# A change to a kernel

A Trainium2 kernel in Tile for eight cores. Each change is traced through the code before it is run; then its result is given, and at the end why.

## The reference

~~~python
import numpy as np
import jax
import jax.numpy as jnp
def _softmax(x, axis=-1):
    return jax.nn.softmax(x, axis=axis)
def _gelu(x):
    return jax.nn.gelu(x, approximate=True)
def _silu(x):
    return jax.nn.silu(x)
def _sigmoid(x):
    return jax.nn.sigmoid(x)
def _layernorm(x, axis=-1, eps=1e-05):
    m = jnp.mean(x, axis=axis, keepdims=True)
    v = jnp.var(x, axis=axis, keepdims=True)
    return (x - m) / jnp.sqrt(v + eps)
def _scatter_add(tgt, idx, src, axis=0):
    return tgt.at[idx].add(src)
def _segment_sum(src, seg, n):
    return jax.ops.segment_sum(src, seg, n)
kernel_name = 'mk_xattn_ffn_d1_seqx_r4_a539ad'
def setup_float32(seed: int=0):
    np.random.seed(seed)
    _w = jnp.asarray
    def _rec_inputs():
        import jax
        import jax.numpy as jnp
        _rk = jax.random.key(0)
        x = 0.0003765 + 1 * jax.random.normal(jax.random.fold_in(_rk, 1), (8, 256, 512), jnp.float32)
        _lenS = 256 - jax.random.randint(jax.random.fold_in(_rk, 7), (8,), 0, max(1, 256 // 4) + 1, jnp.int32)
        _lenS2 = 256 - jax.random.randint(jax.random.fold_in(_rk, 8), (8,), 0, max(1, 256 // 4) + 1, jnp.int32)
        _ctx_2048P = jax.random.normal(jax.random.fold_in(_rk, 11), (8, 16, 512), jnp.float32)
        _ctx_2048c = jax.random.dirichlet(jax.random.fold_in(_rk, 511), 0.3 * jnp.ones((16,), jnp.float32), (8, 256))
        _ctx_2048t = jnp.einsum('bsk,bkd->bsd', _ctx_2048c, _ctx_2048P)
        _ctx_2048t = _ctx_2048t * jax.lax.rsqrt(jnp.mean(jnp.square(_ctx_2048t)) + 1e-12) * 0.953939
        ctx_2048 = -0.000292821 + 1.00034 * (_ctx_2048t + 0.3 * jax.random.normal(jax.random.fold_in(_rk, 611), (8, 256, 512), jnp.float32))
        return (x, ctx_2048)
    x, ctx_2048 = _rec_inputs()
    def _L0_xattn_setup():
        import jax, jax.numpy as jnp
        import numpy as np
        key = jax.random.key(0)
        k1, k2, k3, k4, k5 = jax.random.split(key, 5)
        B, D_MODEL, L = (2, 256, 512)
        HEAD_DIM = 8
        H = D_MODEL // HEAD_DIM
        return {'k': jax.random.normal(k1, (B, D_MODEL, L), dtype=jnp.float32), 'v': jax.random.normal(k2, (B, D_MODEL, L), dtype=jnp.float32), 'q': jax.random.normal(k3, (B, D_MODEL, L), dtype=jnp.float32), 'ssm_kernel': jax.random.normal(k4, (H, L), dtype=jnp.float32), 'D': jax.random.normal(k5, (H,), dtype=jnp.float32), 'head_dim': HEAD_DIM}
    _L0_xattn_all = _L0_xattn_setup()
    _L0_xattn_in = {k: v for k, v in _L0_xattn_all.items() if k in ('ssm_kernel', 'D')}
    del _L0_xattn_all
    def _L0_ffn_setup():
        import jax, jax.numpy as jnp
        import numpy as np
        HIDDEN = 512
        INTER = 2048
        BATCH, LOCAL_SEQ = (2, 1024)
        key = jax.random.key(0)
        k1, k2, k3 = jax.random.split(key, 3)
        h_shard = jax.random.normal(k1, (BATCH, LOCAL_SEQ, HIDDEN), dtype=jnp.float32)
        w_gate_up = jax.random.normal(k2, (2 * INTER, HIDDEN), dtype=jnp.float32) * 0.02
        w_down = jax.random.normal(k3, (HIDDEN, INTER), dtype=jnp.float32) * 0.02
        return {'h_shard': h_shard, 'w_gate_up': w_gate_up, 'w_down': w_down}
    _L0_ffn_all = _L0_ffn_setup()
    _L0_ffn_in = {k: v for k, v in _L0_ffn_all.items() if k in ('w_gate_up', 'w_down')}
    del _L0_ffn_all
    return {'x': x, 'ctx_2048': ctx_2048, 'L0_xattn_ssm_kernel': _L0_xattn_in['ssm_kernel'], 'L0_xattn_D': _L0_xattn_in['D'], 'L0_ffn_w_gate_up': _L0_ffn_in['w_gate_up'], 'L0_ffn_w_down': _L0_ffn_in['w_down']}
def reference_float32(x, ctx_2048, L0_xattn_ssm_kernel, L0_xattn_D, L0_ffn_w_gate_up, L0_ffn_w_down):
    import jax
    import jax.numpy as jnp
    def _L0_xattn_ref(k, v, q, ssm_kernel, D, head_dim):
        import jax, jax.numpy as jnp
        import numpy as np
        B, HD, L = k.shape
        H = HD // head_dim
        fft_size = 2 * L
        k_ = k.reshape(B, H, head_dim, L)
        v_ = v.reshape(B, H, head_dim, L)
        q_ = q.reshape(B, H, head_dim, L)
        kv = jnp.einsum('bhil,bhjl->bijhl', k_, v_)
        kv_f = jnp.fft.rfft(kv, n=fft_size)
        kernel_f = jnp.fft.rfft(ssm_kernel, n=fft_size)
        y = jnp.fft.irfft(kv_f * kernel_f, n=fft_size)[..., :L]
        out = y + kv * D[None, None, None, :, None]
        out = jnp.einsum('bijhl,bhil->bjhl', out, q_)
        out = jnp.transpose(out, (0, 2, 1, 3)).reshape(B, H * head_dim, L)
        return out.astype(k.dtype)
    def _L0_ffn_ref(h_shard, w_gate_up, w_down):
        import jax, jax.numpy as jnp
        import numpy as np
        HIDDEN = 512
        INTER = 2048
        BATCH, LOCAL_SEQ = (2, 1024)
        batch, local_seq, hidden = h_shard.shape
        gate_up = jnp.einsum('bsh,oh->bso', h_shard, w_gate_up)
        gate, up = jnp.split(gate_up, 2, axis=-1)
        h = jax.nn.silu(gate) * up
        out = jnp.einsum('bsi,hi->bsh', h, w_down)
        return out
    x = x + _L0_xattn_ref(ctx_2048, ctx_2048, _layernorm(x, axis=-1), L0_xattn_ssm_kernel, L0_xattn_D, 8)
    x = x + _L0_ffn_ref(_layernorm(x, axis=-1), L0_ffn_w_gate_up, L0_ffn_w_down)
    return x
_drawn_inputs = setup_float32
def setup_float32(seed=0):
    import zlib
    import numpy as np
    out = dict(_drawn_inputs(seed))
    spreads = {}
    factors = {'L0_ffn_w_gate_up': 8.0, 'L0_ffn_w_down': 8.0}
    for name, (base, spread) in spreads.items():
        noise = np.random.default_rng([zlib.crc32(name.encode()), seed]).standard_normal(out[name].shape)
        drawn = base * np.exp(spread * noise) if base else spread * noise
        out[name] = jnp.asarray(drawn.astype(out[name].dtype))
    for name, factor in factors.items():
        out[name] = (out[name] * factor).astype(out[name].dtype)
    return out
def setup_inputs():
    return {k: jnp.asarray(v).astype(jnp.bfloat16) for k, v in setup_float32(0).items()}
def reference(**inputs):
    out = reference_float32(**{k: v.astype(jnp.float32) for k, v in inputs.items()})
    return jax.tree.map(lambda v: v.astype(jnp.bfloat16), out)
~~~

## The kernel

This version passes the check below.

~~~python
import concourse.bass as bass
from concourse import mybir
from concourse.masks import make_identity
BF16 = mybir.dt.bfloat16
F32 = mybir.dt.float32
ALU = mybir.AluOpType
ACTF = mybir.ActivationFunctionType
EPS = 1e-5
GROUPS = [list(range(8))]
def input_shard_spec():
    ax = ("core_a", "core_b", "hbm")
    return {
        "x": (None, ax, None),
        "ctx_2048": (None, ax, None),
        "L0_xattn_ssm_kernel": (ax, None),
        "L0_xattn_D": (ax,),
        "L0_ffn_w_gate_up": (ax, None),
        "L0_ffn_w_down": (None, ax),
    }
def raw(ap, offset, dims):
    return bass.AP(tensor=ap.tensor, offset=ap.offset + offset, ap=[list(ap.ap[0])] + dims)
def kernel(tc, ins, outs):
    nc = tc.nc
    out = outs[0]
    x = ins["x"][:, :, :].rearrange("(t b) q l -> t q b l", t=2)
    ctx = ins["ctx_2048"][:, :, :].rearrange("(t b) q l -> t q b l", t=2)
    sk, dd = ins["L0_xattn_ssm_kernel"], ins["L0_xattn_D"]
    wgu = ins["L0_ffn_w_gate_up"][:, :].rearrange("(c p) h -> c p h", p=128)
    wd = ins["L0_ffn_w_down"][:, :].rearrange("(c p) i -> p c i", p=128)
    with tc.sbuf_pool(name="sbuf", bufs=1) as sb, tc.psum_pool(name="psum", bufs=1) as ps, \
            tc.tile_pool(name="dram", bufs=1, space=bass.MemoryType.DRAM) as dr:
        def tile(name, shape, dt=BF16, **kw):
            return sb.tile(shape, dt, name=name, **kw)
        def bank(name, shape, dt, tag, bufs):
            return ps.tile(shape, dt, name=name, tag=tag, bufs=bufs)
        ident = tile("ident", [128, 128])
        ctx_sb = [tile(f"ctx{t}", [128, 512]) for t in range(2)]
        x_sb = [tile(f"x{t}", [128, 512]) for t in range(2)]
        wg_sb = [tile(f"wg{c}", [128, 512]) for c in range(4)]
        wd_sb = tile("wd_sb", [128, 4, 256])
        d_bc = tile("d_bc", [128, 4])
        zero = tile("zero", [128, 512])
        pad = dr.tile([4, 256], BF16, name="pad")
        toepA = tile("toepA", [128, 4, 384])
        toep0 = tile("toep0", [128, 4, 128])
        mhalf = tile("mhalf", [128, 1], F32)
        scr = tile("scr", [128, 1])
        nc.vector.memset(zero[:], 0.0)
        nc.scalar.dma_start(out=pad[:, 0:128], in_=zero[0:4, 0:128])
        nc.sync.dma_start(out=pad[:, 128:256], in_=sk[:, 0:128])
        nc.sync.dma_start(out=ctx_sb[0][:], in_=ctx[0])
        nc.sync.dma_start(out=x_sb[0][:], in_=x[0])
        ska = sk[:]
        nc.sync.dma_start(out=toepA[:], in_=bass.AP(tensor=ska.tensor, offset=ska.offset + 1,
                                                    ap=[[1, 128], [512, 4], [1, 384]]))
        nc.scalar.dma_start(out=d_bc[:], in_=bass.AP(tensor=dd[:].tensor, offset=dd[:].offset, ap=[[0, 128], [1, 4]]))
        nc.scalar.activation(scr[:], zero[:, 0:1], ACTF.Silu)
        nc.sync.dma_start(out=wg_sb[0][:], in_=wgu[0])
        pa = pad[:]
        nc.sync.dma_start(out=toep0[:], in_=bass.AP(tensor=pa.tensor, offset=pa.offset + 1,
                                                    ap=[[1, 128], [256, 4], [1, 128]]))
        nc.sync.dma_start(out=ctx_sb[1][:], in_=ctx[1])
        for c in range(1, 4):
            nc.sync.dma_start(out=wg_sb[c][:], in_=wgu[c])
        nc.sync.dma_start(out=x_sb[1][:], in_=x[1])
        nc.sync.dma_start(out=wd_sb[:], in_=wd)
        make_identity(nc, ident[:])
        nc.gpsimd.memset(mhalf[:], -0.5)
        wp = bank("wp", [128, 512], F32, "yp", 3)
        for _ in range(6):
            nc.tensor.matmul(wp[:], zero[:, 0:128], zero[:], start=True, stop=True)
        wgT = [tile(f"wgT{c}", [128, 4, 128]) for c in range(4)]
        wdT = tile("wdT", [128, 2, 512])
        wgA = [tile(f"wgA{c}", [128, 8, 512]) for c in range(4)]
        wdA = tile("wdA", [128, 8, 1024])
        cols = [(0, 0, 512), (1, 0, 256), (1, 256, 256)]
        every = [tile(f"every{k}", [128, 8, n]) for k, (_, _, n) in enumerate(cols)]
        fin = [tile(f"fin{k}", [128, n]) for k, (_, _, n) in enumerate(cols)]
        k2 = [tile(f"k2_{t}", [128, 16, 64]) for t in range(2)]
        q2 = [tile(f"q2_{t}", [128, 16, 64]) for t in range(2)]
        kv = [tile(f"kv_{t}", [128, 16, 144]) for t in range(2)]
        x2 = [tile(f"x2_{t}", [128, 512], F32) for t in range(2)]
        xnT = [tile(f"xnT_{t}", [128, 4, 128]) for t in range(2)]
        hT = [tile(f"hT_{t}", [128, 16, 128]) for t in range(2)]
        with tc.collective(replica_groups=GROUPS, sems=8,
                           shared_outs=[a[:] for a in wgA] + [wdA[:]] + [e[:] for e in every]) as cc:
            def broadcast(k, dst, src):
                inc = cc.remote_dma_broadcast_einops(dst, src, remote_sem=cc.sems[k], repeat="R p f -> S p R f")
                cc.wait_inc(cc.sems[k], inc, acquire=[dst])
            def transpose4(src):
                pt = bank("pt", [128, 4, 128], BF16, "mix", 3)
                for b in range(4):
                    nc.tensor.transpose(pt[:, b, :], src(b), ident[:])
                return pt
            def rstd(stats, tag):
                mv = tile(f"mv{tag}", [128, 2], F32)
                ve = tile(f"ve{tag}", [128, 1], F32)
                rs = tile(f"rs{tag}", [128, 1], F32)
                nc.vector.bn_aggr(out=mv[:], in_=stats)
                nc.vector.tensor_scalar(out=ve[:], in0=mv[:, 1:2], scalar1=EPS, scalar2=None, op0=ALU.add)
                nc.gpsimd.tensor_tensor(out=rs[:], in0=ve[:], in1=mhalf[:], op=ALU.pow)
                return mv, rs
            def keys(t):
                cr = tile(f"cr{t}", [128, 4, 128])
                src = raw(ctx_sb[t][:], 127, [[128, 4], [-1, 128]])
                (nc.gpsimd if t else nc.vector).tensor_copy(out=cr[:], in_=src)
                pt = transpose4(lambda b: cr[:, b, :])
                v = pt[:].rearrange("p a (h e) -> p (a h) e", h=4)
                kk = k2[t]
                nc.vector.tensor_copy(out=kk[:, :, 0:32], in_=v)
                nc.scalar.copy(out=kk[:, :, 32:48], in_=v[:, :, 0:16])
                nc.scalar.activation(kv[t][:, :, 0:32], kk[:, :, 0:32], ACTF.Square)
                for d in range(1, 5):
                    n = 32 if d < 4 else 16
                    eng = nc.gpsimd if d == 4 or (t and d == 3) else nc.vector
                    eng.tensor_mul(out=kv[t][:, :, d * 32:d * 32 + n], in0=kk[:, :, 0:n], in1=kk[:, :, d * 4:d * 4 + n])
            def queries(t):
                st = tile(f"sta{t}", [128, 6], F32)
                nc.vector.bn_stats(out=st[:], in_=x_sb[t][:])
                mv, rs = rstd(st[:], f"a{t}")
                qn = tile(f"qn{t}", [128, 512])
                nc.vector.tensor_scalar(out=qn[:], in0=x_sb[t][:], scalar1=mv[:, 0:1], scalar2=rs[:],
                                        op0=ALU.subtract, op1=ALU.mult)
                pt = transpose4(lambda b: qn[:, b * 128:(b + 1) * 128])
                v = pt[:].rearrange("p a (h e) -> p (a h) e", h=4)
                nc.scalar.copy(out=q2[t][:, :, 0:32], in_=v)
                (nc.scalar.copy if t else nc.vector.tensor_copy)(out=q2[t][:, :, 32:64], in_=v)
            def weights_gu(c):
                pt = transpose4(lambda b: wg_sb[c][:, b * 128:(b + 1) * 128])
                nc.scalar.copy(out=wgT[c][:], in_=pt[:])
                broadcast(c, wgA[c][:], wgT[c][:].rearrange("p a b -> p (a b)"))
            def weights_down():
                for i in range(2):
                    pt = transpose4(lambda b: wd_sb[:, b, i * 128:(i + 1) * 128])
                    nc.scalar.copy(out=wdT[:, i], in_=pt[:].rearrange("p a b -> p (a b)"))
                broadcast(4, wdA[:], wdT[:].rearrange("p a b -> p (a b)"))
            def conv(t, lb, ys, y4):
                for hp in range(2):
                    yp = bank("yp", [128, 2, 144], F32, "yp", 3)
                    for hh in range(2):
                        h = hp * 2 + hh
                        for s in range(lb + 1):
                            w = toep0[:, h, :] if s == lb else toepA[:, h, (lb - s - 1) * 128:(lb - s) * 128]
                            nc.tensor.matmul(yp[:, hh, :], w, kv[t][:, s * 4 + h, :], start=(s == 0), stop=(s == lb))
                    hs = slice(2 * hp, 2 * hp + 2)
                    v = yp[:, :, 0:128].rearrange("p h (d e) -> p h d e", d=4)
                    nc.scalar.copy(out=ys[:, hs, :, 16:48], in_=v)
                    nc.scalar.copy(out=ys[:, hs, 1:4, 4:16], in_=v[:, :, 1:4, 20:32])
                    nc.scalar.copy(out=y4[:, hs, :], in_=yp[:, :, 128:144])
            def mix(t, lb, acc):
                ys = tile("ys", [128, 4, 4, 48], tag="ys", bufs=3)
                y4 = tile("y4", [128, 4, 16], tag="y4", bufs=3)
                conv(t, lb, ys, y4)
                pr = tile("pr", [128, 8, 128], tag="pr", bufs=3)
                q, y, z, p = q2[t][:, lb * 4:lb * 4 + 4, :], ys[:], y4[:], pr[:]
                nc.vector.tensor_mul(out=raw(p, 0, [[128, 4], [32, 4], [1, 32]]),
                                     in0=raw(q, 32, [[-4, 4], [64, 4], [1, 32]]),
                                     in1=raw(y, 16, [[44, 4], [192, 4], [1, 32]]))
                nc.vector.tensor_mul(out=raw(p, 640, [[128, 3], [32, 4], [1, 32]]),
                                     in0=raw(q, 4, [[4, 3], [64, 4], [1, 32]]),
                                     in1=raw(y, 64, [[48, 3], [192, 4], [1, 32]]))
                nc.vector.tensor_mul(out=raw(p, 512, [[32, 4], [16, 2], [1, 16]]),
                                     in0=raw(q, 16, [[64, 4], [16, 2], [1, 16]]),
                                     in1=raw(z, 0, [[16, 4], [0, 2], [1, 16]]))
                col = (lb % 2) * 128
                for m in range(8):
                    nc.tensor.matmul(acc[:, col:col + 128], pr[:, m, :], ident[:], start=False,
                                     stop=(m == 7), skip_group_check=True)
            def attention(t, after=lambda step: None):
                st = tile(f"stb{t}", [128, 2, 6], F32)
                accs = []
                for half in range(2):
                    acc = bank("acc", [128, 256], F32, "acc", 2)
                    accs.append(acc)
                    nc.tensor.matmul(acc[:], ident[:], x_sb[t][:, half * 256:(half + 1) * 256], start=True, stop=False,
                                     skip_group_check=True)
                    for lb in (2 * half, 2 * half + 1):
                        mix(t, lb, acc)
                        after(lb)
                    nc.vector.bn_stats(out=st[:, half, :], in_=acc[:])
                mv, rs = rstd(st[:], f"b{t}")
                nm = tile(f"nm{t}", [128, 1], F32)
                nc.vector.scalar_tensor_tensor(out=nm[:], in0=mv[:, 0:1], scalar=-1.0, in1=rs[:], op0=ALU.mult, op1=ALU.mult)
                xn = tile(f"xn{t}", [128, 512])
                nc.vector.tensor_scalar(out=xn[:, 0:256], in0=accs[0][:], scalar1=mv[:, 0:1], scalar2=rs[:],
                                        op0=ALU.subtract, op1=ALU.mult)
                nc.scalar.activation(xn[:, 256:512], accs[1][:], ACTF.Identity, bias=nm[:], scale=rs[:])
                pt = transpose4(lambda b: xn[:, b * 128:(b + 1) * 128])
                nc.scalar.copy(out=xnT[t][:, 0:2], in_=pt[:, 0:2])
                nc.vector.tensor_copy(out=xnT[t][:, 2:4], in_=pt[:, 2:4])
                for half in range(2):
                    nc.scalar.copy(out=x2[t][:, half * 256:(half + 1) * 256], in_=accs[half][:])
            def gate_up(t, c, gp):
                gu = bank("gu", [128, 2, 2, 128], F32, "mix", 3)
                for j in range(2):
                    for u in range(2):
                        for hb in range(4):
                            nc.tensor.matmul(gu[:, u, j, :], wgA[c][:, 2 * gp + j + 4 * u, hb * 128:(hb + 1) * 128],
                                             xnT[t][:, hb, :], start=(hb == 0), stop=(hb == 3))
                sg = tile("sg", [128, 2, 128], tag="sg", bufs=3)
                nc.scalar.activation(sg[:], gu[:, 0], ACTF.Silu)
                s = c * 4 + gp * 2
                nc.vector.tensor_mul(out=hT[t][:, s:s + 2, :], in0=sg[:], in1=gu[:, 1])
            def down(k):
                t, lo, n = cols[k]
                dn = bank("dn", [128, n], F32, "acc", 2)
                for s in range(16):
                    ib = (s % 4) * 4 + s // 4
                    o = (ib % 2) * 512 + lo
                    nc.tensor.matmul(dn[:], hT[t][:, s, :], wdA[:, ib // 2, o:o + n], start=(s == 0), stop=(s == 15))
                nc.vector.tensor_add(out=fin[k][:], in0=dn[:], in1=x2[t][:, lo:lo + n])
                broadcast(5 + k, every[k][:], fin[k][:])
                dst = out[t * 4:t * 4 + 4, :, lo:lo + n].rearrange("b (r q) l -> q b r l", r=8)
                nc.sync.dma_start(out=dst, in_=every[k][:])
            keys(0)
            queries(0)
            dI = tile("dI", [128, 4, 128])
            d_f = tile("d_f", [128, 4], F32)
            nc.gpsimd.tensor_copy(out=d_f[:], in_=d_bc[:])
            flip = raw(ident[:], 127, [[-1, 128]])
            for h in range(4):
                nc.gpsimd.tensor_scalar(out=dI[:, h, :], in0=flip, scalar1=d_f[:, h:h + 1], scalar2=None, op0=ALU.mult)
            nc.vector.tensor_add(out=toep0[:], in0=toep0[:], in1=dI[:])
            weights_gu(0)
            attention(0)
            for c in range(1, 4):
                weights_gu(c)
            weights_down()
            keys(1)
            queries(1)
            order = [(c, gp) for c in range(4) for gp in range(2)]
            it = iter(order)
            def filler(lb):
                for _ in range(2):
                    gate_up(0, *next(it))
            attention(1, filler)
            for c, gp in it:
                gate_up(0, c, gp)
            down(0)
            for c, gp in order:
                gate_up(1, c, gp)
            down(1)
            down(2)
~~~

## The check

Each version is built for the chip and then run in the instruction-level simulator with its race detector on. The run must end, and the outputs must be finite and agree with the reference within bounds. A version can fail by a data race, a semaphore race, a deadlock, NaN or inf, wrong values, a read of memory that it has not written, or a refusal by the build. The simulator fills memory that was never written with NaN and refuses most reads of bytes that still belong to an earlier tile. Tile gives a tile its slot at its first write; tiles of one tag take their slots in the order in which the code first writes them, while other ready work may be reordered; a deadlock over slots is found when the kernel is built.

## Change 1, to the kernel above

~~~diff
--- before.py
+++ after.py
@@ -27,7 +27,8 @@
     sk, dd = ins["L0_xattn_ssm_kernel"], ins["L0_xattn_D"]
     wgu = ins["L0_ffn_w_gate_up"][:, :].rearrange("(c p) h -> c p h", p=128)
     wd = ins["L0_ffn_w_down"][:, :].rearrange("(c p) i -> p c i", p=128)
-    with tc.sbuf_pool(name="sbuf", bufs=1) as sb, tc.psum_pool(name="psum", bufs=1) as ps, \
+    E = mybir.EngineType
+    with tc.manual_schedule(engines={E.PE, E.Activation, E.DVE, E.Pool, E.SP}), tc.sbuf_pool(name="sbuf", bufs=1) as sb, tc.psum_pool(name="psum", bufs=1) as ps, \
             tc.tile_pool(name="dram", bufs=1, space=bass.MemoryType.DRAM) as dr:
         def tile(name, shape, dt=BF16, **kw):
             return sb.tile(shape, dt, name=name, **kw)
@@ -45,27 +46,30 @@
         toep0 = tile("toep0", [128, 4, 128])
         mhalf = tile("mhalf", [128, 1], F32)
         scr = tile("scr", [128, 1])
+        z4 = tile("z4", [4, 128])
+        nc.vector.memset(z4[:], 0.0)
         nc.vector.memset(zero[:], 0.0)
-        nc.scalar.dma_start(out=pad[:, 0:128], in_=zero[0:4, 0:128])
+        nc.scalar.dma_start(out=pad[:, 0:128], in_=z4[:])
+        nc.sync.dma_start(out=ctx_sb[0][:], in_=ctx[0])
         nc.sync.dma_start(out=pad[:, 128:256], in_=sk[:, 0:128])
-        nc.sync.dma_start(out=ctx_sb[0][:], in_=ctx[0])
         nc.sync.dma_start(out=x_sb[0][:], in_=x[0])
         ska = sk[:]
         nc.sync.dma_start(out=toepA[:], in_=bass.AP(tensor=ska.tensor, offset=ska.offset + 1,
                                                     ap=[[1, 128], [512, 4], [1, 384]]))
-        nc.scalar.dma_start(out=d_bc[:], in_=bass.AP(tensor=dd[:].tensor, offset=dd[:].offset, ap=[[0, 128], [1, 4]]))
-        nc.scalar.activation(scr[:], zero[:, 0:1], ACTF.Silu)
         nc.sync.dma_start(out=wg_sb[0][:], in_=wgu[0])
         pa = pad[:]
         nc.sync.dma_start(out=toep0[:], in_=bass.AP(tensor=pa.tensor, offset=pa.offset + 1,
                                                     ap=[[1, 128], [256, 4], [1, 128]]))
         nc.sync.dma_start(out=ctx_sb[1][:], in_=ctx[1])
-        for c in range(1, 4):
+        nc.sync.dma_start(out=wg_sb[1][:], in_=wgu[1])
+        nc.sync.dma_start(out=x_sb[1][:], in_=x[1])
+        for c in range(2, 4):
             nc.sync.dma_start(out=wg_sb[c][:], in_=wgu[c])
-        nc.sync.dma_start(out=x_sb[1][:], in_=x[1])
         nc.sync.dma_start(out=wd_sb[:], in_=wd)
+        nc.scalar.activation(scr[:], zero[:, 0:1], ACTF.Silu)
         make_identity(nc, ident[:])
         nc.gpsimd.memset(mhalf[:], -0.5)
+        nc.gpsimd.dma_start(out=d_bc[:], in_=bass.AP(tensor=dd[:].tensor, offset=dd[:].offset, ap=[[0, 128], [1, 4]]))
         wp = bank("wp", [128, 512], F32, "yp", 3)
         for _ in range(6):
             nc.tensor.matmul(wp[:], zero[:, 0:128], zero[:], start=True, stop=True)
@@ -100,107 +104,138 @@
                 nc.vector.tensor_scalar(out=ve[:], in0=mv[:, 1:2], scalar1=EPS, scalar2=None, op0=ALU.add)
                 nc.gpsimd.tensor_tensor(out=rs[:], in0=ve[:], in1=mhalf[:], op=ALU.pow)
                 return mv, rs
-            def keys(t):
-                cr = tile(f"cr{t}", [128, 4, 128])
-                src = raw(ctx_sb[t][:], 127, [[128, 4], [-1, 128]])
-                (nc.gpsimd if t else nc.vector).tensor_copy(out=cr[:], in_=src)
-                pt = transpose4(lambda b: cr[:, b, :])
-                v = pt[:].rearrange("p a (h e) -> p (a h) e", h=4)
-                kk = k2[t]
-                nc.vector.tensor_copy(out=kk[:, :, 0:32], in_=v)
-                nc.scalar.copy(out=kk[:, :, 32:48], in_=v[:, :, 0:16])
-                nc.scalar.activation(kv[t][:, :, 0:32], kk[:, :, 0:32], ACTF.Square)
-                for d in range(1, 5):
-                    n = 32 if d < 4 else 16
-                    eng = nc.gpsimd if d == 4 or (t and d == 3) else nc.vector
-                    eng.tensor_mul(out=kv[t][:, :, d * 32:d * 32 + n], in0=kk[:, :, 0:n], in1=kk[:, :, d * 4:d * 4 + n])
-            def queries(t):
+            V, A, G = nc.vector, nc.scalar, nc.gpsimd
+            S = {}
+            def k_rev(t, eng):
+                S["cr", t] = tile(f"cr{t}", [128, 4, 128])
+                eng.tensor_copy(out=S["cr", t][:], in_=raw(ctx_sb[t][:], 127, [[128, 4], [-1, 128]]))
+            def k_tr(t):
+                pt = transpose4(lambda b: S["cr", t][:, b, :])
+                S["k", t] = pt[:].rearrange("p a (h e) -> p (a h) e", h=4)
+            def k_main(t):
+                V.tensor_copy(out=k2[t][:, :, 0:32], in_=S["k", t])
+            def k_dup(t):
+                A.copy(out=k2[t][:, :, 32:48], in_=S["k", t][:, :, 0:16])
+            def k_sq(t):
+                A.activation(kv[t][:, :, 0:32], k2[t][:, :, 0:32], ACTF.Square)
+            def k_mul(t, d, eng):
+                n = 32 if d < 4 else 16
+                eng.tensor_mul(out=kv[t][:, :, d * 32:d * 32 + n], in0=k2[t][:, :, 0:n], in1=k2[t][:, :, d * 4:d * 4 + n])
+            def q_stats(t):
                 st = tile(f"sta{t}", [128, 6], F32)
-                nc.vector.bn_stats(out=st[:], in_=x_sb[t][:])
-                mv, rs = rstd(st[:], f"a{t}")
-                qn = tile(f"qn{t}", [128, 512])
-                nc.vector.tensor_scalar(out=qn[:], in0=x_sb[t][:], scalar1=mv[:, 0:1], scalar2=rs[:],
-                                        op0=ALU.subtract, op1=ALU.mult)
-                pt = transpose4(lambda b: qn[:, b * 128:(b + 1) * 128])
-                v = pt[:].rearrange("p a (h e) -> p (a h) e", h=4)
-                nc.scalar.copy(out=q2[t][:, :, 0:32], in_=v)
-                (nc.scalar.copy if t else nc.vector.tensor_copy)(out=q2[t][:, :, 32:64], in_=v)
-            def weights_gu(c):
-                pt = transpose4(lambda b: wg_sb[c][:, b * 128:(b + 1) * 128])
-                nc.scalar.copy(out=wgT[c][:], in_=pt[:])
+                V.bn_stats(out=st[:], in_=x_sb[t][:])
+                S["q", t] = rstd(st[:], f"a{t}")
+            def q_norm(t):
+                mv, rs = S["q", t]
+                S["qn", t] = tile(f"qn{t}", [128, 512])
+                V.tensor_scalar(out=S["qn", t][:], in0=x_sb[t][:], scalar1=mv[:, 0:1], scalar2=rs[:],
+                                op0=ALU.subtract, op1=ALU.mult)
+            def q_tr(t):
+                pt = transpose4(lambda b: S["qn", t][:, b * 128:(b + 1) * 128])
+                S["qt", t] = pt[:].rearrange("p a (h e) -> p (a h) e", h=4)
+            def q_copy(t, half, copy):
+                copy(out=q2[t][:, :, half * 32:half * 32 + 32], in_=S["qt", t])
+            def w_tr(c):
+                S["w", c] = transpose4(lambda b: wg_sb[c][:, b * 128:(b + 1) * 128])
+            def w_send(c):
+                A.copy(out=wgT[c][:], in_=S["w", c][:])
                 broadcast(c, wgA[c][:], wgT[c][:].rearrange("p a b -> p (a b)"))
-            def weights_down():
-                for i in range(2):
-                    pt = transpose4(lambda b: wd_sb[:, b, i * 128:(i + 1) * 128])
-                    nc.scalar.copy(out=wdT[:, i], in_=pt[:].rearrange("p a b -> p (a b)"))
+            def wd_tr(i):
+                S["wd", i] = transpose4(lambda b: wd_sb[:, b, i * 128:(i + 1) * 128])
+            def wd_copy(i):
+                A.copy(out=wdT[:, i], in_=S["wd", i][:].rearrange("p a b -> p (a b)"))
+            def wd_send():
                 broadcast(4, wdA[:], wdT[:].rearrange("p a b -> p (a b)"))
-            def conv(t, lb, ys, y4):
+            def toep_diag():
+                dI = tile("dI", [128, 4, 128])
+                d3 = raw(d_bc[:], 0, [[1, 4], [0, 128]])
+                V.tensor_mul(out=dI[:], in0=raw(ident[:], 127, [[0, 4], [-1, 128]]), in1=d3)
+                S["dI"] = dI
+            def toep_add():
+                V.tensor_add(out=toep0[:], in0=toep0[:], in1=S["dI"][:])
+            def conv(t, lb, part):
+                if part != 1:
+                    S["yp", t, lb] = []
                 for hp in range(2):
-                    yp = bank("yp", [128, 2, 144], F32, "yp", 3)
+                    if part != 1:
+                        S["yp", t, lb].append(bank("yp", [128, 2, 144], F32, "yp", 3))
+                    yp = S["yp", t, lb][hp]
                     for hh in range(2):
                         h = hp * 2 + hh
                         for s in range(lb + 1):
+                            if (s == lb and part == 0) or (s < lb and part == 1):
+                                continue
                             w = toep0[:, h, :] if s == lb else toepA[:, h, (lb - s - 1) * 128:(lb - s) * 128]
-                            nc.tensor.matmul(yp[:, hh, :], w, kv[t][:, s * 4 + h, :], start=(s == 0), stop=(s == lb))
+                            nc.tensor.matmul(yp[:, hh, :], w, kv[t][:, s * 4 + h, :], start=(hh == 0 and s == 0), stop=(s == lb),
+                                             skip_group_check=True)
+            def evac(t, lb):
+                ys = tile("ys", [128, 4, 4, 48], tag="ys", bufs=3)
+                y4 = tile("y4", [128, 4, 16], tag="y4", bufs=3)
+                S["y", t, lb] = ys, y4
+                for hp in range(2):
+                    yp = S["yp", t, lb][hp]
                     hs = slice(2 * hp, 2 * hp + 2)
                     v = yp[:, :, 0:128].rearrange("p h (d e) -> p h d e", d=4)
-                    nc.scalar.copy(out=ys[:, hs, :, 16:48], in_=v)
-                    nc.scalar.copy(out=ys[:, hs, 1:4, 4:16], in_=v[:, :, 1:4, 20:32])
-                    nc.scalar.copy(out=y4[:, hs, :], in_=yp[:, :, 128:144])
-            def mix(t, lb, acc):
-                ys = tile("ys", [128, 4, 4, 48], tag="ys", bufs=3)
-                y4 = tile("y4", [128, 4, 16], tag="y4", bufs=3)
-                conv(t, lb, ys, y4)
+                    A.copy(out=ys[:, hs, :, 16:48], in_=v)
+                    A.copy(out=ys[:, hs, 1:4, 4:16], in_=v[:, :, 1:4, 20:32])
+                    A.copy(out=y4[:, hs, :], in_=yp[:, :, 128:144])
+            def prod(t, lb):
+                ys, y4 = S["y", t, lb]
                 pr = tile("pr", [128, 8, 128], tag="pr", bufs=3)
+                S["pr", t, lb] = pr
                 q, y, z, p = q2[t][:, lb * 4:lb * 4 + 4, :], ys[:], y4[:], pr[:]
-                nc.vector.tensor_mul(out=raw(p, 0, [[128, 4], [32, 4], [1, 32]]),
-                                     in0=raw(q, 32, [[-4, 4], [64, 4], [1, 32]]),
-                                     in1=raw(y, 16, [[44, 4], [192, 4], [1, 32]]))
-                nc.vector.tensor_mul(out=raw(p, 640, [[128, 3], [32, 4], [1, 32]]),
-                                     in0=raw(q, 4, [[4, 3], [64, 4], [1, 32]]),
-                                     in1=raw(y, 64, [[48, 3], [192, 4], [1, 32]]))
-                nc.vector.tensor_mul(out=raw(p, 512, [[32, 4], [16, 2], [1, 16]]),
-                                     in0=raw(q, 16, [[64, 4], [16, 2], [1, 16]]),
-                                     in1=raw(z, 0, [[16, 4], [0, 2], [1, 16]]))
-                col = (lb % 2) * 128
+                V.tensor_mul(out=raw(p, 0, [[128, 4], [32, 4], [1, 32]]),
+                             in0=raw(q, 32, [[-4, 4], [64, 4], [1, 32]]),
+                             in1=raw(y, 16, [[44, 4], [192, 4], [1, 32]]))
+                V.tensor_mul(out=raw(p, 640, [[128, 3], [32, 4], [1, 32]]),
+                             in0=raw(q, 4, [[4, 3], [64, 4], [1, 32]]),
+                             in1=raw(y, 64, [[48, 3], [192, 4], [1, 32]]))
+                V.tensor_mul(out=raw(p, 512, [[32, 4], [16, 2], [1, 16]]),
+                             in0=raw(q, 16, [[64, 4], [16, 2], [1, 16]]),
+                             in1=raw(z, 0, [[16, 4], [0, 2], [1, 16]]))
+            def acc_x(t, half):
+                S["acc", t, half] = bank("acc", [128, 256], F32, "acc", 2)
+                nc.tensor.matmul(S["acc", t, half][:], ident[:], x_sb[t][:, half * 256:(half + 1) * 256],
+                                 start=True, stop=False, skip_group_check=True)
+            def red(t, lb):
+                acc, col = S["acc", t, lb // 2], (lb % 2) * 128
                 for m in range(8):
-                    nc.tensor.matmul(acc[:, col:col + 128], pr[:, m, :], ident[:], start=False,
+                    nc.tensor.matmul(acc[:, col:col + 128], S["pr", t, lb][:, m, :], ident[:], start=False,
                                      stop=(m == 7), skip_group_check=True)
-            def attention(t, after=lambda step: None):
-                st = tile(f"stb{t}", [128, 2, 6], F32)
-                accs = []
+            def n_stats(t, half):
+                if ("st", t) not in S:
+                    S["st", t] = tile(f"stb{t}", [128, 2, 6], F32)
+                V.bn_stats(out=S["st", t][:, half, :], in_=S["acc", t, half][:])
+            def n_rstd(t):
+                S["n", t] = rstd(S["st", t][:], f"b{t}")
+            def n_norm(t):
+                mv, rs = S["n", t]
+                nm = tile(f"nm{t}", [128, 1], F32)
+                xn = tile(f"xn{t}", [128, 512])
+                S["xn", t] = xn
+                V.scalar_tensor_tensor(out=nm[:], in0=mv[:, 0:1], scalar=-1.0, in1=rs[:], op0=ALU.mult, op1=ALU.mult)
+                A.activation(xn[:, 256:512], S["acc", t, 1][:], ACTF.Identity, bias=nm[:], scale=rs[:])
+                V.tensor_scalar(out=xn[:, 0:256], in0=S["acc", t, 0][:], scalar1=mv[:, 0:1], scalar2=rs[:],
+                                op0=ALU.subtract, op1=ALU.mult)
+            def n_tr(t):
+                pt = transpose4(lambda b: S["xn", t][:, b * 128:(b + 1) * 128])
+                A.copy(out=xnT[t][:, 0:2], in_=pt[:, 0:2])
+                V.tensor_copy(out=xnT[t][:, 2:4], in_=pt[:, 2:4])
+            def n_keep(t):
                 for half in range(2):
-                    acc = bank("acc", [128, 256], F32, "acc", 2)
-                    accs.append(acc)
-                    nc.tensor.matmul(acc[:], ident[:], x_sb[t][:, half * 256:(half + 1) * 256], start=True, stop=False,
-                                     skip_group_check=True)
-                    for lb in (2 * half, 2 * half + 1):
-                        mix(t, lb, acc)
-                        after(lb)
-                    nc.vector.bn_stats(out=st[:, half, :], in_=acc[:])
-                mv, rs = rstd(st[:], f"b{t}")
-                nm = tile(f"nm{t}", [128, 1], F32)
-                nc.vector.scalar_tensor_tensor(out=nm[:], in0=mv[:, 0:1], scalar=-1.0, in1=rs[:], op0=ALU.mult, op1=ALU.mult)
-                xn = tile(f"xn{t}", [128, 512])
-                nc.vector.tensor_scalar(out=xn[:, 0:256], in0=accs[0][:], scalar1=mv[:, 0:1], scalar2=rs[:],
-                                        op0=ALU.subtract, op1=ALU.mult)
-                nc.scalar.activation(xn[:, 256:512], accs[1][:], ACTF.Identity, bias=nm[:], scale=rs[:])
-                pt = transpose4(lambda b: xn[:, b * 128:(b + 1) * 128])
-                nc.scalar.copy(out=xnT[t][:, 0:2], in_=pt[:, 0:2])
-                nc.vector.tensor_copy(out=xnT[t][:, 2:4], in_=pt[:, 2:4])
-                for half in range(2):
-                    nc.scalar.copy(out=x2[t][:, half * 256:(half + 1) * 256], in_=accs[half][:])
-            def gate_up(t, c, gp):
+                    A.copy(out=x2[t][:, half * 256:(half + 1) * 256], in_=S["acc", t, half][:])
+            def gate_up(t, g):
+                c, gp = g // 2, g % 2
                 gu = bank("gu", [128, 2, 2, 128], F32, "mix", 3)
-                for j in range(2):
-                    for u in range(2):
+                for u in range(2):
+                    for j in range(2):
                         for hb in range(4):
                             nc.tensor.matmul(gu[:, u, j, :], wgA[c][:, 2 * gp + j + 4 * u, hb * 128:(hb + 1) * 128],
                                              xnT[t][:, hb, :], start=(hb == 0), stop=(hb == 3))
                 sg = tile("sg", [128, 2, 128], tag="sg", bufs=3)
-                nc.scalar.activation(sg[:], gu[:, 0], ACTF.Silu)
+                A.activation(sg[:], gu[:, 0], ACTF.Silu)
                 s = c * 4 + gp * 2
-                nc.vector.tensor_mul(out=hT[t][:, s:s + 2, :], in0=sg[:], in1=gu[:, 1])
+                V.tensor_mul(out=hT[t][:, s:s + 2, :], in0=sg[:], in1=gu[:, 1])
             def down(k):
                 t, lo, n = cols[k]
                 dn = bank("dn", [128, n], F32, "acc", 2)
@@ -208,36 +243,112 @@
                     ib = (s % 4) * 4 + s // 4
                     o = (ib % 2) * 512 + lo
                     nc.tensor.matmul(dn[:], hT[t][:, s, :], wdA[:, ib // 2, o:o + n], start=(s == 0), stop=(s == 15))
-                nc.vector.tensor_add(out=fin[k][:], in0=dn[:], in1=x2[t][:, lo:lo + n])
+                V.tensor_add(out=fin[k][:], in0=dn[:], in1=x2[t][:, lo:lo + n])
                 broadcast(5 + k, every[k][:], fin[k][:])
                 dst = out[t * 4:t * 4 + 4, :, lo:lo + n].rearrange("b (r q) l -> q b r l", r=8)
                 nc.sync.dma_start(out=dst, in_=every[k][:])
-            keys(0)
-            queries(0)
-            dI = tile("dI", [128, 4, 128])
-            d_f = tile("d_f", [128, 4], F32)
-            nc.gpsimd.tensor_copy(out=d_f[:], in_=d_bc[:])
-            flip = raw(ident[:], 127, [[-1, 128]])
-            for h in range(4):
-                nc.gpsimd.tensor_scalar(out=dI[:, h, :], in0=flip, scalar1=d_f[:, h:h + 1], scalar2=None, op0=ALU.mult)
-            nc.vector.tensor_add(out=toep0[:], in0=toep0[:], in1=dI[:])
-            weights_gu(0)
-            attention(0)
-            for c in range(1, 4):
-                weights_gu(c)
-            weights_down()
-            keys(1)
-            queries(1)
-            order = [(c, gp) for c in range(4) for gp in range(2)]
-            it = iter(order)
-            def filler(lb):
-                for _ in range(2):
-                    gate_up(0, *next(it))
-            attention(1, filler)
-            for c, gp in it:
-                gate_up(0, c, gp)
+            k_rev(0, V)
+            k_tr(0)
+            k_main(0)
+            k_dup(0)
+            k_sq(0)
+            k_mul(0, 4, G)
+            q_stats(0)
+            k_mul(0, 1, V)
+            toep_diag()
+            k_mul(0, 2, V)
+            k_mul(0, 3, V)
+            w_tr(0)
+            conv(0, 3, 0)
+            q_norm(0)
+            w_send(0)
+            toep_add()
+            q_tr(0)
+            conv(0, 3, 1)
+            q_copy(0, 0, V.tensor_copy)
+            q_copy(0, 1, V.tensor_copy)
+            acc_x(0, 1)
+            acc_x(0, 0)
+            k_rev(1, G)
+            evac(0, 3)
+            conv(0, 2, 2)
+            prod(0, 3)
+            evac(0, 2)
+            k_tr(1)
+            conv(0, 1, 2)
+            red(0, 3)
+            k_main(1)
+            prod(0, 2)
+            evac(0, 1)
+            conv(0, 0, 2)
+            red(0, 2)
+            prod(0, 1)
+            k_mul(1, 4, G)
+            n_stats(0, 1)
+            evac(0, 0)
+            k_dup(1)
+            red(0, 1)
+            w_tr(1)
+            w_send(1)
+            prod(0, 0)
+            k_sq(1)
+            red(0, 0)
+            k_mul(1, 1, V)
+            n_stats(0, 0)
+            n_rstd(0)
+            k_mul(1, 3, G)
+            k_mul(1, 2, V)
+            q_stats(1)
+            n_norm(0)
+            w_tr(2)
+            n_tr(0)
+            n_keep(0)
+            w_send(2)
+            gate_up(0, 0)
+            w_tr(3)
+            w_send(3)
+            gate_up(0, 1)
+            conv(1, 3, 2)
+            evac(1, 3)
+            q_norm(1)
+            q_tr(1)
+            q_copy(1, 0, A.copy)
+            q_copy(1, 1, A.copy)
+            acc_x(1, 1)
+            acc_x(1, 0)
+            gate_up(0, 2)
+            prod(1, 3)
+            conv(1, 2, 2)
+            evac(1, 2)
+            gate_up(0, 3)
+            prod(1, 2)
+            conv(1, 1, 2)
+            evac(1, 1)
+            red(1, 3)
+            gate_up(0, 4)
+            prod(1, 1)
+            conv(1, 0, 2)
+            evac(1, 0)
+            red(1, 2)
+            n_stats(1, 1)
+            gate_up(0, 5)
+            prod(1, 0)
+            red(1, 1)
+            red(1, 0)
+            n_stats(1, 0)
+            n_rstd(1)
+            wd_tr(0)
+            wd_copy(0)
+            wd_tr(1)
+            wd_copy(1)
+            wd_send()
+            gate_up(0, 6)
+            n_norm(1)
+            gate_up(0, 7)
+            n_tr(1)
+            n_keep(1)
             down(0)
-            for c, gp in order:
-                gate_up(1, c, gp)
+            for g in range(8):
+                gate_up(1, g)
             down(1)
             down(2)
~~~

### Trace

1. Hunks, in order.
 - The pools open under `tc.manual_schedule(engines=...)`, naming PE, Activation, DVE, Pool and SP.
 - New tile `z4` [4,128]; `pad[:, 0:128]` is filled from it. Loads are reordered, and `d_bc` moves to the gpsimd queue.
 - `keys`, `queries`, `weights_*`, `mix` and `attention` are cut into small functions that pass tiles through the dict `S`. `toep_diag` builds `dI` with one Vector multiply.
 - `conv` gains `part` and the flag `start=(hh == 0 and s == 0)`.
 - Accumulators are opened half 1 first. `gate_up` loops `u` outside `j`.
 - A hand-written order replaces the calls. Tags: `yp` 3, `mix` 3, `acc` 2 banks (8 in all); `ys`, `y4`, `pr`, `sg` 3 each.

2. Loads. `z4` is written by `nc.vector.memset(z4[:], 0.0)` before its DMA. The read of `pad` runs from element 1 to 1+127+768+127 = 1023, the last of 4*256, so it is in bounds. It is traced after both writes of `pad`, on two queues. Queue order would not order these DMAs; the tracked dependence on the `pad` tile does, by completion semaphores that Tile generates. `zero` is set before the Silu and the warm-up matmuls read it. The moved `d_bc` load is a plain copy without a cast, and its first reader, `toep_diag`, comes later.

3. `toep_diag`. Is the new operand legal? `raw(d_bc[:], 0, [[1, 4], [0, 128]])` touches elements 0..3 of a 4-element row; `raw(ident[:], 127, [[0, 4], [-1, 128]])` touches 127 down to 0. Both keep dim 0 as the partition, both are bf16 in SBUF starting at partition 0, and repeats occur only in sources. One factor is 0 or 1, so `dI` holds the exact bf16 value of D. `toep_add` follows it, and `conv(0, 3, 1)`, whose matmuls are the first to read `toep0`, follows that.

4. Key side. `k_mul(1, 4, G)` stands before `k_dup(1)`: does it read unwritten columns? With d=4 and n=16 it reads 0:16 and 16:32, both from `k_main(1)`. d=1,2,3 read up to 36, 40 and 44, and for t=1 they come after `k_dup(1)`; for t=0 `k_dup(0)` precedes every multiply. All of kv columns 0:144 are written: 0:32 by `k_sq`, 32:128 by d=1..3, 128:144 by d=4. `conv(0, 3, 0)` and `conv(1, 3, 2)` both follow the complete set.

5. `conv` flags. For `lb=3`, part 0, bank hp=0: hh=0, s=0 has start, then s=1,2 add. hh=1, s=0 lacks start. Does it add to what the bank held before? The Trainium skill's PSUM page says that the first matmul's flag clears the bits of the whole 2 KiB bank over the quadrants written, and that a later matmul without it overwrites where the bit is clear. The output has 128 partitions, so all four quadrants are cleared; columns 144:288 therefore overwrite, then s=1,2 add.
 Part 1 issues s=3 for hh=0 and hh=1, both without start, and adds on set bits. The old `start=(s == 0)` at hh=1 would have cleared hh=0's bits while that sum was open in part 0; the new condition avoids this. Middle trip lb=2, part 2: s=0,1,2 for hh=0, then hh=1 begins on clear bits. Last, lb=0: hh=0 starts and stops, and hh=1 overwrites. Right in each case.

6. `yp` slots. `wp` takes bank 0 and is never read; `conv(0, 3, 0)` takes 1 and 2. `conv(0, 2, 2)` needs bank 0, free after the warm-up, and bank 1 after `evac(0, 3)`, which stands before it. `conv(0, 1, 2)` stands after `evac(0, 2)`, `conv(0, 0, 2)` after `evac(0, 1)`, `conv(1, 3, 2)` after `evac(0, 0)`. For t=1 each conv follows the preceding evac. No slot waits for a reader written later.

7. `mix` slots. Writes run k0, w0, q0, k1, w1, w2, n0, g0, w3, g1, q1, and so on.
 - k1 takes k0's slot, read by `k_main(0)` and `k_dup(0)` above it.
 - w1 follows `w_send(0)`; w2 follows both `q_copy(0, ...)`.
 - n0 needs k1 free, and `k_dup(1)` is earlier.
 - g0 uses w1's slot; w3 and g1 use those of w2 and n0, whose readers, in `w_send(2)` and inside `n_tr(0)`, are both earlier.
 - `wd_tr(1)` and later tiles have their readers directly behind them.
 No cycle with in-order queues: every awaited reader is earlier in the text.

8. `acc` slots. `acc_x(0, 1)` and `acc_x(0, 0)` fill both banks. t=1 reuses them after `n_stats`, `n_norm` and `n_keep(0)`, all written earlier. `down(0)` follows `n_keep(1)`, and `down(2)` waits for the add of `down(0)`. Each half starts once with 256 columns and its `red` calls add. `n_stats(0, 1)` follows red 3 and 2, and `n_stats(0, 0)` follows red 1 and 0; the same holds for t=1.

9. SBUF rings. The fourth `ys` and `y4`, at `evac(0, 0)`, need `prod(0, 3)`, which is earlier. The fourth `pr`, at `prod(0, 0)`, needs `red(0, 3)`, also earlier. `prod(1, 3)`, `prod(1, 2)`, `prod(1, 1)` and `prod(1, 0)` need red(0,2), red(0,1), red(0,0) and red(1,3), all earlier. The `ys` reads start at d0 column 16, d1 12, d2 8, d3 4, inside the written columns.

10. `gate_up`. With `u` outside, `gu[:, 0]` is finished while matmuls still write `gu[:, 1]` in the same bank. Can Silu collide with them? Silu is traced after all 16 matmuls, and Tile serialises same-bank accesses of two engines within a tensor, so it must follow the u=1 matmuls too. The multiply reads `sg`, so it follows Silu. Each column group completes its four `hb` before the next start, so cleared bits lose nothing. `k_main`/`k_dup` and the two copies in `n_tr` share banks under the same bank rule.

11. Collective. Semaphores 0..7 keep one broadcast each, and destinations are not reused. Every core issues 0,1,2,3,4,5,6,7 in the same order. g=2,3 read `wgA[1]` after `w_send(1)`; g=4,5 and 6,7 follow `w_send(2)` and `w_send(3)`; `down(0)` follows `wd_send()`. Even a wait held in order on one queue needs only sends that each peer has issued by then. The bodies of `broadcast` and its library calls are unchanged; how `manual_schedule` places its waits is not printed.

12. Weighing. The riskiest new access is the hh=1 accumulation without its own start; `start=(hh == 0 and s == 0)` clears the bank that it then overwrites. Slot order and producer order close at every place traced. The remaining doubt is the unseen behaviour of `manual_schedule` with the collective waits. The forecast is that the version passes.

Verdict before the run: it passes the check (chance of passing: 84 in 100).

### Result

The version passed the check.

## Why change 1 passed

A near version gave wrong values:

~~~text
AssertionError: relative error 3.822352e-01 > 2e-2
assert 0.382235172324699 < 0.02
~~~

From that version to this one:

~~~diff
--- before.py
+++ after.py
@@ -167,5 +167,5 @@
                                 continue
                             w = toep0[:, h, :] if s == lb else toepA[:, h, (lb - s - 1) * 128:(lb - s) * 128]
-                            nc.tensor.matmul(yp[:, hh, :], w, kv[t][:, s * 4 + h, :], start=(s == 0), stop=(s == lb),
+                            nc.tensor.matmul(yp[:, hh, :], w, kv[t][:, s * 4 + h, :], start=(hh == 0 and s == 0), stop=(s == lb),
                                              skip_group_check=True)
             def evac(t, lb):
~~~

The easiest place to break is `conv(0, 3, 0)` followed by `conv(0, 3, 1)`: the sums of both heads of a bank stay open while other matmuls are issued. By the Trainium skill's PSUM page, a first matmul clears the written bits of its whole 2 KiB bank over the quadrants it writes, and a later matmul overwrites wherever the bit is clear.

With `start=(hh == 0 and s == 0)`, each bank is cleared once. Head hh=1 then overwrites its own clear columns, 144:288, at s=0 and adds at s=1 and 2; in part 1, s=3 adds for both heads.

The near version's `start=(s == 0)` also fires at hh=1. That clears the bits of hh=0 after its s=0..2 sums, with no error raised. In part 1, the s=3 matmul of hh=0 then overwrites them, so heads 0 and 2 of t=0, lb=3 keep only the diagonal term. That is finite and wrong, which fits "relative error 3.822352e-01 > 2e-2"; the message names no tile, but the diff has only this line.

The kernel before change 1 also has `start=(s == 0)`, yet there the loop finishes hh=0, up to `stop=(s == lb)`, before hh=1 begins. The calls with part 2 keep that order too.

The trace in hindsight. Step 5 decided it: it found that `start=(s == 0)` at hh=1 "would have cleared hh=0's bits while that sum was open in part 0", and the near version's wrong values bear that out. Steps 6 to 9 recount correctly: three `yp` banks, three `mix` banks, two `acc` banks, and every awaited reader is written earlier.

Steps 11 and 12 left open how `manual_schedule` deals with the collective waits, since its code is not printed. `cc.wait_inc` only declares a count and by default holds no engine; later accesses of the acquired buffers wait. The pass settles that doubt for this version in the simulator, not for a chip.

To carry over. When a change splits an accumulation so that two heads sharing a PSUM bank and its quadrants are open at once, check that no matmul but the first issued there carries the start flag and that the heads use disjoint columns.
